# A change to a kernel

A Trainium2 kernel in raw Bass. Each change is traced through the code before it is run; then its result is given, and at the end why.

## The inputs

From the reference program:

~~~python
kernel_name = 'mk_decoder_postln_d1_seqx_r4_be1f2b'
~~~

The reference program's inputs, by name, type and shape:

~~~text
x: float32 [16, 128, 256]
ctx_1024: float32 [16, 128, 256]
L0_attn_Wq: float32 [256, 256]
L0_attn_bq: float32 [256]
L0_attn_Wk: float32 [256, 256]
L0_attn_bk: float32 [256]
L0_attn_Wv: float32 [256, 256]
L0_attn_bv: float32 [256]
L0_attn_Wo: float32 [256, 256]
L0_attn_bo: float32 [256]
L0_attn_ln_g: float32 [256]
L0_attn_ln_b: float32 [256]
L0_xattn_Wq: float32 [256, 256]
L0_xattn_bq: float32 [256]
L0_xattn_Wk: float32 [256, 256]
L0_xattn_bk: float32 [256]
L0_xattn_Wv: float32 [256, 256]
L0_xattn_bv: float32 [256]
L0_xattn_Wo: float32 [256, 256]
L0_xattn_bo: float32 [256]
L0_ffn_wg1: float32 [256, 64]
L0_ffn_bg1: float32 [64]
L0_ffn_wg2: float32 [64, 8]
L0_ffn_w_in: float32 [8, 256, 512]
L0_ffn_w_out: float32 [8, 512, 256]
~~~

## The kernel

This version passes the check below. Parts that the changes do not touch are left out, as marked.

~~~python
from contextlib import ExitStack
import numpy as np
import concourse.bass as bass
from concourse import mybir
f32 = mybir.dt.float32
f16 = mybir.dt.float16
bf16 = mybir.dt.bfloat16
ACT = mybir.ActivationFunctionType
ALU = mybir.AluOpType
AX = mybir.AxisListType
NB, S, D = 16, 128, 256
NH, DH = 16, 16
NE, HID, G = 8, 512, 64
P = 128
KC = D // P
HC = HID // P
WSCALE = 256.0
# ... lines 18 to 23 left out
HALVES = 2
TW = HALVES * P
UNITS = (2 * NB * S + NE * (P - 1)) // P
SMALL = NE + (UNITS - NE) % 2
BIG = (UNITS - SMALL) // HALVES
MAXT = BIG + SMALL
WHOLE = [-(-(2 * S * seen - NE * (TW - 1)) // TW) for seen in EDGE[1:]]
FULL, MID = WHOLE[0], WHOLE[-1]
NX = 7
NW = 5
CAP = NB * S + TW
RW = D + 8
# ... lines 36 to 42 left out
def decoder_layer(nc, x, ctx, wpack, rows, vecs, wg1, bg1, wg2, w_in, w_out, out):
# ... lines 44 to 46 left out
    with es:
# ... lines 48 to 75 left out
        QV = pair("QV", [P, 2 * D])
# ... lines 77 to 86 left out
        QKT = pair("QKT", [P, 2 * KC, P])
        ST = pair("ST", [P, KC, P])
        OT = pair("OT", [P, KC, P])
# ... lines 90 to 93 left out
        R = pair("R", [P, 2, D])
        R1, R2 = ([r[:, k, :] for r in R] for k in range(2))
        X1 = pair("X1", [P, D])
        X1T = pair("X1T", [P, KC, P])
        K2 = pair("K2", [P, KC, P])
        V2 = pair("V2", [P, NH, 32])
# ... lines 100 to 107 left out
        NT = pair("NT", [P, 2, KC, P])
        O2T = [t[:, 0, :, :] for t in NT]
        REC = sb("REC", [P, NB, RW])
        X2T = pair("X2T", [P, KC, P])
# ... lines 112 to 114 left out
        TX = [rows_all[:].rearrange("p b d -> p (b d)")[:, HALVES * RW * k:HALVES * RW * (k + 1)]
# ... lines 116 to 129 left out
        second = sb("second", [P, NB])
# ... lines 131 to 141 left out
        before = sb("before", [P, P], f16)
# ... lines 143 to 162 left out
        dest = sb("dest", [P, 2, NB], mybir.dt.int32)
# ... lines 164 to 167 left out
        gate = free[:, 216:216 + 4 * MAXT].rearrange("p (t v f) -> p t v f", v=2, f=HALVES)
# ... lines 169 to 187 left out
        HF = [scratch[:, 1024 * k:1024 * k + 1024].rearrange("p (h t) -> p h t", h=HC) for k in range(2)]
        HH = [t[:].bitcast(f16).rearrange("p (h t) -> p h t", h=HC) for t in QV]
        HL = [t[:].rearrange("p k d -> p (k d)").bitcast(f16).rearrange("p (h t) -> p h t", h=HC) for t in R]
        Y = [t[:].rearrange("p c t -> p (c t)").rearrange("p (f d) -> p f d", f=HALVES) for t in QKT]
# ... lines 192 to 196 left out
        bank = [es.enter_context(nc.psum_tensor(f"bank{i}", [P, 512], f32)) for i in range(8)]
        def chunks(t, n, w=P):
            return t[:, 0:n * w].rearrange("p (c w) -> p c w", c=n)
# ... lines 200 to 236 left out
        s_tld = [sem(f"s_tld{k}") for k in range(NX)]
        s_tT, s_tTh, s_tTl = sem("s_tT"), sem("s_tTh"), sem("s_tTl")
        s_wt = [sem(f"s_wt{k}") for k in range(NW)]
        s_y, s_tables = sem("s_y"), sem("s_tables")
        s_yld = [sem(f"s_yld{g}") for g in range(NB // GT)]
        s_blank = sem("s_blank")
        s_ewh, s_ewl, s_up, s_hf = sem("s_ewh"), sem("s_ewl"), sem("s_up"), sem("s_hf")
        s_hh, s_hl, s_dn = sem("s_hh"), sem("s_hl"), sem("s_dn")
        s_put = [[sem(f"s_put{k}{f}") for f in range(HALVES)] for k in range(2)]
# ... lines 246 to 255 left out
        def halves(t):
            return HALVES if t < BIG else 1
        def upto(t):
            return HALVES * min(t, BIG) + max(t - BIG, 0)
# ... lines 260 to 263 left out
        def split3(pe, dst, a_h, a_l, b_h, b_l, n=KC):
# ... lines 265 to 283 left out
        def _(sp):
# ... lines 285 to 307 left out
            sp.dma_start(rows_of(slice(NE * CAP, NE * CAP + TW)), blanks).then_inc(s_spare, 16)
# ... lines 309 to 325 left out
            def tile_load(t, first=None):
                if t >= NX:
                    sp.wait_ge(s_y, upto(t - NX + 1))
                if t == BIG:
                    sp.wait_ge(s_tables, NG + 2)
                n = halves(t)
                first = first_of(t) if first is None else first
                sp.dma_start(TX[t % NX][:, 0:n, :], rows_of(bass.ds(first, n * P), n)).then_inc(s_tld[t % NX], 16)
# ... lines 334 to 337 left out
            sp.wait_ge(s_tables, 1)
# ... lines 339 to 343 left out
            sp.wait_ge(s_tables, 2)
# ... lines 345 to 352 left out
            sp.wait_ge(s_tables, 3)
# ... lines 354 to 357 left out
            sp.wait_ge(s_tables, NG + 1)
            def tile_weights(t):
# ... lines 360 to 363 left out
                if k >= NW:
                    sp.wait_ge(s_dn, t - NW + 1)
# ... lines 366 to 378 left out
            for f in range(HALVES):
                for r in range(2):
                    sp.wait_ge(s_put[r][f], 16 * put_of(r, f))
# ... lines 382 to 391 left out
        def _(pool):
# ... lines 393 to 399 left out
            for p in range(2):
                pool.memset(NM[p][:], 0.0).then_inc(s_cst, 1)
                pool.memset(V2[p][:], 0.0).then_inc(s_cst, 1)
# ... lines 403 to 429 left out
            pool.iota(spare_i[:], [[TW, MAXT], [P, HALVES]], base=0, channel_multiplier=1).then_inc(s_cst, 1)
# ... lines 431 to 438 left out
            def norm(n, p, b, src, dst, signal):
# ... lines 440 to 442 left out
                pool.tensor_scalar(dst, src, mv[n][p][:, 0:1], rstd[n][p][:], ALU.subtract, ALU.mult).then_inc(signal, 1)
            def scatter(n):
# ... lines 445 to 448 left out
                pool.indirect_dma_start(bkt, bass.IndirectOffsetOnAxis(ap=dest[:, k, b:b + 1], axis=0), REC[:, b, :], None)\
                    .then_inc(s_scat[group(b)], 16)
            def emit(step, b, p, half):
                if step == "qs":
# ... lines 453 to 455 left out
                    pool.tensor_tensor(QS[p][:].rearrange("p (h d) -> p h d", h=NH),
                                       QV[p][:, 0:D].rearrange("p (h d) -> p h d", h=NH),
                                       qmax[p][:].unsqueeze(2).to_broadcast([P, NH, DH]),
                                       ALU.subtract).then_inc(s_qs, 1)
                if step == "qn":
                    pool.wait_ge(s_qrec, b + 1)
                    pool.tensor_tensor(QE[p][:].rearrange("p (h d) -> p h d", h=NH),
                                       QE[p][:].rearrange("p (h d) -> p h d", h=NH),
                                       qrec[p][:].unsqueeze(2).to_broadcast([P, NH, DH]),
                                       ALU.mult).then_inc(s_qn, 1)
# ... lines 466 to 472 left out
                if step == "pw0":
# ... lines 474 to 476 left out
                if step == "n1":
# ... lines 478 to 480 left out
                    norm(1, p, b, R1[p], X1[p][:], s_x1)
                if step == "x1b":
# ... lines 483 to 490 left out
                if step == "nr":
                    pool.wait_ge(s_cstb, 6)
                    pool.wait_ge(s_nt, b + 1)
                    pool.tensor_scalar(NT[p][:, 1, :, :], NT[p][:, 1, :, :], -1.0, 2.0, ALU.mult, ALU.add).then_inc(s_two, 1)
                    pool.wait_ge(s_two, b + 1)
                    pool.tensor_tensor(O2T[p], O2T[p], NT[p][:, 1, :, :], ALU.mult).then_inc(s_o2T, 1)
                if step in ("pw1", "pw2"):
                    power(int(step[-1]), p, b)
                if step == "n2":
                    norm(2, p, b, R2[p], REC[:, b, 0:D], s_x2)
                if step == "sc":
# ... lines 502 to 506 left out
                if step == "past_nat":
                    pool.wait_ge(s_nat, 4 * b + 4)
                if step == "past_pv":
                    pool.wait_ge(s_pv, 4 * b + 4)
                if step == "past_mT":
                    pool.wait_ge(s_mT, b + 1)
# ... lines 513 to 520 stand in the diff
                pool.wait_ge(s_home, t + 1)
                for f in range(halves(t)):
                    pool.wait_ge(s_y, upto(t) + f + 1)
                    pool.nop(nofuse=True)
                    pool.indirect_dma_start(parts, bass.IndirectOffsetOnAxis(ap=home[:, t, f:f + 1], axis=0),
                                            Y[t % 2][:, f, :], None).then_inc(s_put[t % 2][f], 16)
            for t in range(MAXT):
                put(t)
            def sum_of_choices(g):
                rows = slice(GT * g, GT * g + GT)
                pool.wait_ge(s_yld[g], 32)
                pool.tensor_tensor(rows_all[:, rows, :], PT[0][:, rows, :], PT[1][:, rows, :], ALU.add).then_inc(s_fadd, 1)
            for g in range(NB // GT):
                rows = slice(GT * g, GT * g + GT)
# ... lines 535 to 539 left out
        def _(act):
            act.preload_act_table_set("natural_log_exp_and_others")
            def weights_high(q):
                cols = (slice(0, 512), slice(512, 768), slice(768, 1280))[q]
                act.wait_ge(s_w_ld[q], 16)
                act.activation(wh[:, :, cols], stage[:, :, cols], ACT.Copy, scale=PSCALE).then_inc(s_wsp_h, 1)
            weights_high(0)
            def gate_hidden(lo, hi):
# ... lines 548 to 551 left out
                act.activation(pairs, pairs, ACT.Gelu,
                               bias=bg1_c[:], scale=2.0).then_inc(s_gg, 1)
            def copy(dst, src, signal, scale=1.0):
                act.activation(dst, src, ACT.Copy, scale=scale).then_inc(signal, 1)
            def tile_high(t):
                act.wait_ge(s_tT, t + 1)
                if t >= 2:
# ... lines 559 to 564 stand in the diff
                    if past(b, 2):
                        act.wait_ge(s_qv_ps, b - 1)
                        act.wait_ge(s_k_ps, b - 1)
                        act.wait_ge(s_kv_ps, b - 1)
                    copy(XCTh[p][:], chunks(bank[B_XC], 2 * KC), s_xcTh)
                if step == "wh":
                    weights_high(b)
                if step == "gw":
                    act.wait_ge(s_vec_ld, 16)
                    act.wait_ge(s_fold_ps, BO_PS)
                    for c in range(KC):
                        act.activation(wf[:, c, FO:FO + D], wf[:, c, FO:FO + D], ACT.Copy,
                                       scale=vec[:, VG + c:VG + c + 1]).then_inc(s_wo_fold, 1)
                if step == "ke":
# ... lines 579 to 582 left out
                    for c in range(KC):
                        act.activation(KE[p][:, c, :], bank[B_KK][:, c * P:(c + 1) * P], ACT.Exp,
                                       bias=knb[p][:, c:c + 1], scale=1.0 / PSCALE,
# ... lines 586 to 591 left out
                if step == "qkT":
# ... lines 593 to 595 left out
                    copy(QKT[p][:], chunks(bank[B_QK], 2 * KC), s_qkT)
                if step == "OT":
# ... lines 598 to 600 left out
                    copy(OT[p][:], chunks(bank[B_O], KC), s_oT)
                if step == "X1T":
# ... lines 603 to 605 left out
                    copy(X1T[p][:], chunks(bank[B_X1], KC), s_x1sb)
                if step == "K2":
# ... lines 608 to 610 left out
                    for c in range(KC):
                        act.activation(K2[p][:, c, :], bank[B_KV][:, c * P:(c + 1) * P], ACT.Identity,
                                       bias=vec[:, VK2 + c:VK2 + c + 1], scale=1.0 / PSCALE).then_inc(s_k2, 1)
                if step == "V2":
# ... lines 615 to 617 left out
                    copy(V2[p][:].rearrange("p (i q) w -> p i (q w)", q=2).rearrange("p i (x d) -> p i x d", d=DH)[:, :, 0:4:3, :],
                         bank[B_KV][:, D:2 * D].rearrange("p (i q d) -> p i q d", q=2, d=DH), s_v2, 1.0 / PSCALE)
                if step == "QM0":
# ... lines 621 to 623 left out
                    for q in range(2):
                        act.activation(QM[p][:, 0, q, :], bank[B_Q2][:, 0:P], ACT.Identity,
                                       bias=bq2m[:, q, 0:1], scale=mask2[:, q:q + 1]).then_inc(s_qm0, 1)
                if step == "MTc":
# ... lines 628 to 631 left out
                if step[:-1] == "ex":
# ... lines 633 to 636 left out
                    act.activation(EX[p][:, u, :, :], chunks(bank[SC_BANK[u]], 4), ACT.Exp, scale=DH ** -0.5)\
                       .then_inc(s_ex, 1)
                if step == "lns":
                    act.wait_ge(s_pv, 4 * b + 4)
                    act.activation(LS[p][:], bank[B_PV][:, D:2 * D].rearrange("p (c t) -> p c t", c=KC), ACT.Ln).then_inc(s_ln, 1)
                if step == "rec":
# ... lines 643 to 645 left out
                    act.activation(RS[p][:], LS[p][:], ACT.Exp, scale=-1.0).then_inc(s_rec, 1)
                if step == "gelu":
                    gate_hidden(EDGE[b], EDGE[b + 1])
                if step == "forth":
                    act.preload_act_table(ACT.Gelu)
                if step == "back":
                    act.preload_act_table_set("natural_log_exp_and_others")
                if step == "exps":
                    act.wait_ge(s_off, b + 1)
                    rows = slice(EDGE[b], EDGE[b + 1])
                    act.activation(LE[:, rows, :], L[:, rows, :], ACT.Exp).then_inc(s_le, 1)
                if step == "second":
                    act.wait_ge(s_gap, b + 1)
                    rows = slice(EDGE[b], EDGE[b + 1])
                    act.activation(second[:, rows], gap[:, rows], ACT.Exp).then_inc(s_second, 1)
                if step == "lcp":
                    act.wait_ge(s_l_ps, 1)
                    copy(LG[:].rearrange("p b e -> p (b e)"), LGP[0], s_lcp)
                if step == "pcp":
                    act.wait_ge(s_cnt_ps, 1)
# ... lines 666 to 671 stand in the diff
                        act.wait_ge(s_gh, b // 2)
                    copy(X2T[p][:], chunks(bank[B_X2], KC), s_x2sb)
                if step == "gcp" and b % 2:
                    act.wait_ge(s_gh, half + 1)
                    if b >= EARLY:
                        act.wait_ge(s_l_ps, 1)
                    copy(GG[:, half % (EARLY // 2), :], bank[B_GH][:, 0:P], s_gcp)
                if step == "ewh" and b >= 1:
                    e, q = (b - 1) // 2, (b - 1) % 2
                    act.wait_ge(s_ewld[q], 16 * (e + 1))
                    act.activation(EW_v[:, e, 0, q, :], EWF[q], ACT.Copy, scale=WSCALE).then_inc(s_ewh, 1)
            pipeline("XCTh:0 wh:1 XCTh:1 wh:2 qe:0 ke:0 gw:0 qkT:0 qe:1 ke:1 OT:0 K2:0 V2:0 XCTh:2 qkT:1 X1T:0 qe:2 ke:2 OT:1 QM0:0 ewh:1",
                     "ex0/4 ex1/4 ex2/4 ex3/4 XCTh/0 qkT/1 X2T/6 K2/2 X1T/2 MTc/3 V2/2 lns/4 rec/4 ewh/1 "
# ... lines 685 to 713 stand in the diff
            for f in range(HALVES):
                for r in range(2):
                    act.wait_ge(s_put[r][f], 16 * put_of(r, f))
            for g in range(NB // GT):
                act.dma_start(PT[1][:, GT * g:GT * g + GT, :],
                              parts[SPARE + NB * S:SPARE + 2 * NB * S].rearrange("(s b) d -> s b d", b=NB)[:, GT * g:GT * g + GT, :])\
                   .then_inc(s_yld[g], 16)
            for b in range(NB):
                if b % GT == 0:
                    act.wait_ge(s_fnm, b // GT + 1)
                act.activation(rows_all[:, b, :], rows_all[:, b, :], ACT.Identity, scale=frs[:, b:b + 1],
                               bias=fnm[:, b:b + 1]).then_inc(s_fy, 1)
        @block.vector
        def _(dve):
# ... lines 728 to 732 left out
            def weights_low(q):
                dve.wait_ge(s_wsp_h, q + 1)
                cols = (slice(0, 512), slice(512, 768), slice(768, 1280))[q]
                for c in range(KC):
                    dve.scalar_tensor_tensor(wl[:, c, cols], stage[:, c, cols], PSCALE, wh[:, c, cols],
                                             ALU.mult, ALU.subtract).then_inc(s_wsp_l, 1)
# ... lines 739 to 744 left out
            def wo_middle():
                dve.wait_ge(s_fold_ps, MEAN_PS)
                for c in range(KC):
                    dve.tensor_tensor(wf[:, c, FO:FO + D], wf[:, c, FO:FO + D], bank[B_AO][:, D:2 * D], ALU.subtract)\
                       .then_inc(s_folded, 1)
            def masks():
                dve.wait_ge(s_cstb, 6)
                small(dve.tensor_reduce(mask2[:], blockmask[:, 0:P:DH].rearrange("p (a q) -> p q a", q=2), AX.X, ALU.add))
                for q in range(2):
                    small(dve.tensor_scalar(bq2m[:, q, :], vec[:, VQ2:VQ2 + KC], mask2[:, q:q + 1], None, ALU.mult))
            def constants():
                dve.wait_ge(s_cstb, 12)
                small(dve.tensor_copy(along[:], along_i[:]))
                small(dve.tensor_scalar(steps[:], along[:], float(TW), None, ALU.mult))
                small(dve.tensor_scalar(ecap[:], along[:, 0:NE], float(CAP), None, ALU.mult))
                small(dve.tensor_scalar(down8[:], along[:, 0:NE], -1.0, float(NE), ALU.mult, ALU.add))
# ... lines 761 to 763 left out
            def stats(n, p, b, src):
# ... lines 765 to 772 left out
                dve.tensor_scalar(veps[n][p][:], mv[n][p][:, 1:2], grow, grow * EPS, ALU.mult, ALU.add).then_inc(s_ve[n], 1)
            groups = [slice(EDGE[g], EDGE[g + 1]) for g in range(NG)]
            def wide(t):
                return t.unsqueeze(2).to_broadcast([P, t.shape[1], NE])
            def choice(g, k):
# ... lines 778 to 789 left out
                small(dve.tensor_tensor(score[:, rows, :], score[:, rows, :],
                                        down8[:].unsqueeze(1).to_broadcast([P, n, NE]), ALU.mult))
                small(dve.tensor_reduce(mark, score[:, rows, :], AX.X, ALU.max))
                small(dve.tensor_tensor(sel[:, k, rows, :], score[:, rows, :], wide(mark), ALU.is_equal))
                if k == 0:
                    small(dve.scalar_tensor_tensor(rest[:, rows, :], sel[:, 0, rows, :], -1e30, logits, ALU.mult, ALU.add))
                    dve.tensor_tensor(L[:, rows, :], logits, wide(highest[:, 0, rows]), ALU.subtract).then_inc(s_off, 1)
                else:
                    dve.tensor_tensor(selh[:, rows, :], sel[:, 0, rows, :], sel[:, 1, rows, :], ALU.add).then_inc(s_sel, 1)
                    dve.tensor_tensor(gap[:, rows], highest[:, 1, rows], highest[:, 0, rows], ALU.subtract).then_inc(s_gap, 1)
            def first_gate(g):
# ... lines 801 to 804 left out
                small(dve.tensor_scalar(REC[:, rows, RG], lrec[:, rows], 1.0 / WSCALE, None, ALU.mult))
            def second_gate(g):
                rows = groups[g]
                dve.wait_ge(s_second, g + 1)
                dve.tensor_tensor(REC[:, rows, RG + 1], second[:, rows], REC[:, rows, RG], ALU.mult).then_inc(s_rec_ok, 1)
            def destinations(g):
# ... lines 811 to 819 left out
                small(dve.tensor_tensor(spick[:, :, rows, :], sel[:, :, rows, :],
                                        at_row[:, rows, :].unsqueeze(1).to_broadcast([P, 2, n, NE]), ALU.mult))
# ... lines 822 to 824 left out
                dve.tensor_copy(dest[:, :, rows], dest_f[:, :, rows]).then_inc(s_dest, 1)
# ... lines 826 to 831 left out
            def starts(first):
                small(dve.tensor_tensor(ahead[:], lower[:], ntile[:].unsqueeze(1).to_broadcast([P, NE, NE]), ALU.mult))
# ... lines 834 to 836 left out
            def tables_experts(lo, hi, n, hit):
# ... lines 838 to 841 left out
                small(dve.tensor_scalar(down_f[:, lo:hi], texp_f[:, lo:hi], -1.0, float(NE), ALU.mult, ALU.add))
                small(dve.tensor_scalar(texp[:, lo:hi], texp_f[:, lo:hi], float(NE - 1), None, ALU.min))
            def tables(lo, hi, part=None):
                n = hi - lo
                hit = passed[:, lo:hi, :] if lo else passed0[:]
                rows = halves(lo) * P
                if part != 1:
                    tables_experts(lo, hi, n, hit)
                if part == 0:
                    return
                small(dve.scalar_tensor_tensor(origin[:, 0:NE], start[:], -float(rows), ecap[:], ALU.mult, ALU.add))
                if lo:
                    small(dve.scalar_tensor_tensor(origin[:, 0:NE], used[:], float(TW), origin[:, 0:NE], ALU.mult, ALU.add))
                small(dve.tensor_tensor(hit, along[:, 0:NE + 1].unsqueeze(1).to_broadcast([P, n, NE + 1]),
                                        texp_f[:, lo:hi].unsqueeze(2).to_broadcast([P, n, NE + 1]), ALU.is_equal))
                small(dve.tensor_tensor(hit, hit,
                                        origin[:].unsqueeze(1).to_broadcast([P, n, NE + 1]), ALU.mult))
                small(dve.tensor_reduce(base_f[:, lo:hi], hit, AX.X, ALU.add))
                small(dve.scalar_tensor_tensor(base_f[:, lo:hi], along[:, lo:hi], float(rows), base_f[:, lo:hi],
                                               ALU.mult, ALU.add))
                dve.tensor_scalar(base[:, lo:hi], base_f[:, lo:hi], float(NE * CAP), None, ALU.min).then_inc(s_tables, 1)
            def take(limit):
                small(dve.tensor_scalar(room[:], start[:], -1.0, float(limit), ALU.mult, ALU.add))
                small(dve.tensor_scalar(room[:], room[:], 0.0, None, ALU.max))
                small(dve.tensor_tensor(room[:], room[:], ntile[:], ALU.min))
            def whole_tiles(g, part):
                first = WHOLE[g - 1] if g else 0
                if part == 0:
                    over_steps(total[:] if g else PLC[:, EARLY, :], 1, ALU.is_ge)
                    if g:
                        small(dve.tensor_tensor(ntile[:], ntile[:], used[:], ALU.subtract))
                    starts(first)
                if part in (1, 2):
                    tables(first, WHOLE[g], part - 1)
                if part == 3:
                    take(WHOLE[g])
                    if g:
                        small(dve.tensor_tensor(used[:], used[:], room[:], ALU.add))
                    else:
                        small(dve.tensor_copy(used[:], room[:]))
            def big_tiles(part):
                if part == 0:
                    whole_tiles(NG - 1, 3)
                    over_steps(total[:], 0, ALU.is_gt)
                if part == 1:
                    small(dve.tensor_copy(odd[:], ntile[:]))
                    small(dve.tensor_scalar(total[:], total[:], float(P), None, ALU.subtract))
                    over_steps(total[:], 0, ALU.is_gt)
                    small(dve.tensor_tensor(odd[:], odd[:], ntile[:], ALU.add))
                    small(dve.tensor_tensor(ntile[:], ntile[:], used[:], ALU.subtract))
                if part == 2:
                    starts(MID)
                    small(dve.tensor_scalar(start[:], start[:], float(BIG), None, ALU.min))
                    small(dve.tensor_scalar(room[:], start[:], -1.0, float(BIG), ALU.mult, ALU.add))
                    small(dve.tensor_tensor(ntile[:], ntile[:], room[:], ALU.min))
                    small(dve.tensor_tensor(big[:], used[:], ntile[:], ALU.add))
                if part == 3:
                    tables(MID, BIG, 0)
                if part == 4:
                    tables(MID, BIG, 1)
            def small_tiles(part):
                if part == 0:
                    small(dve.tensor_copy(used[:], big[:]))
                    small(dve.scalar_tensor_tensor(ntile[:], big[:], -2.0, odd[:], ALU.mult, ALU.add))
                    starts(BIG)
                if part == 1:
                    tables(BIG, MAXT, 0)
                if part == 2:
                    tables(BIG, MAXT, 1)
            def tables_of_round(t):
                if t < 5:
                    big_tiles(t)
                elif t < 8:
                    small_tiles(t - 5)
            def tile_low(t):
                dve.wait_ge(s_tTh, t + 1)
                if t >= 2:
                    dve.wait_ge(s_up, t - 1)
                n = halves(t) * P
                dve.tensor_tensor(TXl[t % 2][:, :, 0:n], chunks(bank[7 - t % 2], KC, n), TXh[t % 2][:, :, 0:n], ALU.subtract)\
                   .then_inc(s_tTl, 1)
            def whose(t):
                n = halves(t)
                rows = TX[t % NX][:, 0:n, :]
                small(dve.tensor_scalar(mine[:, 0:n, :], rows[:, :, RB:RB + 2], down_f[:, t:t + 1], None, ALU.is_equal))
                small(dve.tensor_tensor(picked[:, :, 0:n, :], rows[:, :, RG:RG + 4].rearrange("p f (v k) -> p v f k", v=2),
# ... lines 928 to 933 stand in the diff
                    dve.wait_ge(s_xcTh, b + 1)
                    dve.tensor_tensor(XCTl[p][:], chunks(bank[B_XC], 2 * KC), XCTh[p][:], ALU.subtract).then_inc(s_xcTl, 1)
                if step == "wl":
                    weights_low(b)
                if step == "bofold":
                    bo_fold()
# ... lines 940 to 945 left out
                if step == "qvsb":
# ... lines 947 to 952 left out
                    dve.scalar_tensor_tensor(QV[p][:], bank[B_QV][:, :], 1.0 / PSCALE, rowb[:, RQV:RQV + 2 * D],
                                             ALU.mult, ALU.add).then_inc(s_qv_sb, 1)
                if step == "kmax":
# ... lines 956 to 958 left out
                    dve.tensor_reduce(kmax[p][:], chunks(bank[B_KK], KC), AX.X, ALU.max).then_inc(s_km, 1)
                    dve.wait_ge(s_km, 2 * b + 1)
                    dve.scalar_tensor_tensor(kmax[p][:], kmax[p][:], 1.0 / PSCALE, vec[:, VK:VK + KC],
                                             ALU.mult, ALU.add).then_inc(s_km, 1)
# ... lines 963 to 965 left out
                    dve.tensor_tensor(knb[p][:], vec[:, VK:VK + KC], kmax[p][:], ALU.subtract).then_inc(s_knb, 1)
# ... lines 967 to 981 left out
                if step == "STm":
# ... lines 983 to 986 left out
                    for c in range(KC):
                        dve.scalar_tensor_tensor(ST[p][:, c, :], bank[B_ST][:, c * P:(c + 1) * P],
                                                 krec[p][:, c:c + 1], blockmask[:], ALU.mult, ALU.mult)\
                           .then_inc(s_st, 1)
                if step == "s0":
                    dve.wait_ge(s_o_ps, b + 1)
                    stats(0, p, b, bank[B_S0][:, 0:D])
                if step == "R1":
# ... lines 995 to 999 left out
                    dve.scalar_tensor_tensor(R1[p], bank[B_AO][:, 0:D], rstd[0][p][:], XB[p][:], ALU.mult, ALU.add)\
                       .then_inc(s_r1, 1)
                if step == "s1":
# ... lines 1003 to 1007 left out
                    stats(1, p, b, R1[p])
                if step == "QM1":
# ... lines 1010 to 1012 left out
                    for q in range(2):
                        dve.tensor_scalar(QM[p][:, 1, q, :], bank[B_Q2B][:, 0:P], mask2[:, q:q + 1],
                                          bq2m[:, q, 1:2], ALU.mult, ALU.add).then_inc(s_qm1, 1)
                if step[:-1] == "mx":
# ... lines 1017 to 1020 left out
                    dve.tensor_reduce(NM[p][:, u, 0:4], chunks(bank[NAT_BANK[u]], 4), AX.X, ALU.max,
                                      negate=True).then_inc(s_mx, 1)
                if step == "O2T":
# ... lines 1024 to 1026 left out
                    dve.tensor_tensor(NT[p][:].rearrange("p h c t -> p h (c t)"),
                                      bank[B_PV][:, :].rearrange("p (h n) -> p h n", h=2),
                                      RS[p][:].rearrange("p c t -> p (c t)").unsqueeze(1).to_broadcast([P, 2, D]),
                                      ALU.mult).then_inc(s_nt, 1)
                if step == "R2":
# ... lines 1032 to 1035 left out
                    dve.tensor_tensor(R2[p], bank[B_AO2][:, 0:D], XR[b % 4], ALU.add).then_inc(s_r2, 1)
                if step == "ewl" and b >= 1:
                    e, q = (b - 1) // 2, (b - 1) % 2
                    dve.wait_ge(s_ewh, b)
                    dve.scalar_tensor_tensor(EW_v[:, e, 1, q, :], EWF[q], WSCALE, EW_v[:, e, 0, q, :],
                                             ALU.mult, ALU.subtract).then_inc(s_ewl, 1)
                if step == "s2":
                    dve.wait_ge(s_r2, b + 1)
                    stats(2, p, b, R2[p])
                if step == "nr":
                    dve.wait_ge(s_nt, b + 1)
                    dve.tensor_scalar(NT[p][:, 1, :, :], NT[p][:, 1, :, :], -1.0, 2.0, ALU.mult, ALU.add).then_inc(s_two, 1)
                    dve.wait_ge(s_two, b + 1)
                    dve.tensor_tensor(O2T[p], O2T[p], NT[p][:, 1, :, :], ALU.mult).then_inc(s_o2T, 1)
                if step == "n1":
# ... lines 1051 to 1054 left out
                    dve.tensor_scalar(X1[p][:], R1[p], mv[1][p][:, 0:1], rstd[1][p][:], ALU.subtract, ALU.mult).then_inc(s_x1, 1)
                if step == "n2":
                    dve.wait_ge(s_rs[2], b + 1)
                    dve.wait_ge(s_x2, b)
                    dve.tensor_scalar(REC[:, b, 0:D], R2[p], mv[2][p][:, 0:1], rstd[2][p][:], ALU.subtract, ALU.mult).then_inc(s_x2, 1)
                if step in ("choice1", "choice2"):
                    choice(b, int(step[-1]) - 1)
                if step == "gate1":
                    first_gate(b)
                if step == "gate2":
                    second_gate(b)
                if step == "dest":
                    destinations(b)
                if step[:5] == "whole":
                    whole_tiles(int(step[5]), b)
                if step == "low":
# ... lines 1071 to 1128 stand in the diff
            def shift_rows(g):
                rows = slice(GT * g, GT * g + GT)
                dve.wait_ge(s_frs, g + 1)
                dve.scalar_tensor_tensor(fnm[:, rows], fmv[:, rows, 0], -1.0, frs[:, rows], ALU.mult, ALU.mult)\
                   .then_inc(s_fnm, 1)
            for g in range(NB // GT):
                rows = slice(GT * g, GT * g + GT)
# ... lines 1136 to 1151 left out
        def _(pe):
            def w(t, col, width):
                return lambda c: t[:, c, col:col + width]
            def feature_major(dst, col, th, tl):
                for f in range(KC):
                    last = split3(pe, dst[:, f * P:(f + 1) * P],
# ... lines 1158 to 1160 left out
            def token_major(dst, col, width, th, tl):
                return split3(pe, dst, lambda c: th[:, c, :], lambda c: tl[:, c, :],
                              w(wh, col, width), w(wl, col, width))
            def full(dst, a, b):
                for c in range(KC):
                    last = pe.matmul(dst, a(c), b(c), start=(c == 0), stop=(c == KC - 1))
                return last
            def turn(dst, src, n):
                for c in range(n):
                    last = pe.transpose(dst[:, c * P:(c + 1) * P], src(c), ident[:])
                return last
            def through(signal, each, part, at):
# ... lines 1173 to 1176 left out
                pe.wait_ge(signal, each * at + part)
# ... lines 1178 to 1181 left out
            def gate_logits(lo, hi, signal):
# ... lines 1183 to 1188 left out
                if signal:
                    last.then_inc(s_l_ps, 1)
            def count(dst, b, n, start, stop):
                return pe.matmul(dst.rearrange("p (r e) -> p r e", e=NE), ones[:], selh[:, b, :].unsqueeze(1).to_broadcast([P, n, NE]),
# ... lines 1193 to 1206 left out
            def rows32(u):
                return slice(32 * u, 32 * u + 32)
            def tile_turn(t):
                pe.wait_ge(s_tld[t % NX], 16 * (t // NX + 1))
                if t >= 2:
                    pe.wait_ge(s_tTl, t - 1)
                n = halves(t)
                for f in range(n):
                    for c in range(KC):
                        last = pe.transpose(bank[7 - t % 2][:, (c * n + f) * P:(c * n + f + 1) * P],
                                            TX[t % NX][:, f, c * P:(c + 1) * P], ident[:])
                last.then_inc(s_tT, 1)
            def expert_of(t):
                if t in WHOLE:
                    pe.wait_ge(s_tables, 2 + WHOLE.index(t))
                return pe.value_load(texp[0:1, t:t + 1], min_val=0, max_val=NE - 1)
            def of_expert(t, e, lo, part):
                return WT[(t - BIG) % NW][:, lo, part, :] if t >= BIG else EW_v[:, e, lo, part, :]
            def up(t, e, hs=range(HC)):
                pe.wait_ge(s_tTl, t + 1)
                if t >= 2:
                    pe.wait_ge(s_hf, upto(t - 1))
                    pe.wait_ge(s_hh, upto(t - 1))
                n = halves(t)
                hc = HC // n
                if t >= BIG:
                    pe.wait_ge(s_wt[(t - BIG) % NW], 16 * ((t - BIG) // NW + 1))
                wi_h, wi_l = (of_expert(t, e, lo, 0).rearrange("p (k h) -> p k h", k=KC) for lo in range(2))
                for h in hs:
                    last = split3(pe, bank[2 * (t % 2) + h // hc][:, h % hc * n * P:(h % hc + 1) * n * P],
                                  lambda c: wi_h[:, c, h * P:(h + 1) * P], lambda c: wi_l[:, c, h * P:(h + 1) * P],
                                  lambda c: TXh[t % 2][:, c, 0:n * P], lambda c: TXl[t % 2][:, c, 0:n * P])
# ... lines 1239 to 1245 stand in the diff
                    pe.wait_ge(s_y, upto(t - 1))
                wo_h, wo_l = (of_expert(t, e, lo, 1).rearrange("p (k d) -> p k d", k=HC) for lo in range(2))
                for h in range(HC):
                    for i, (a, b) in enumerate(((HH, wo_h), (HH, wo_l), (HL, wo_h))):
                        for f in range(n):
# ... lines 1251 to 1260 stand in the diff
                first = counted and b == 0
                if step == "xcT":
                    if first:
                        pe.wait_ge(s_cstb, 1)
                    pe.wait_ge(s_xld[p], 8 * b + 16 - 8 * p)
                    pe.wait_ge(s_cld[p], 8 * b + 16 - 8 * p)
# ... lines 1267 to 1270 left out
                    turn(bank[B_XC], lambda c: XC[p][:, c, :], 2 * KC).then_inc(s_xcT, 1)
# ... lines 1272 to 1306 left out
                if step == "kv2":
# ... lines 1308 to 1316 left out
                if step == "qk":
# ... lines 1318 to 1325 left out
                    turn(bank[B_QK], lambda c: QE[p][:, c * P:(c + 1) * P], KC)
                    turn(bank[B_QK][:, D:2 * D], lambda c: KE[p][:, c, :], KC).then_inc(s_qk_ps, 1)
                if step == "st":
# ... lines 1329 to 1337 left out
                if step == "oT":
# ... lines 1339 to 1351 left out
                if step == "ao":
# ... lines 1353 to 1359 left out
                    full(bank[B_AO][:, 0:D], lambda c: OT[p][:, c, :], lambda c: wf[:, c, FO:FO + D]).then_inc(s_ao_ps, 1)
                if step == "x1T":
# ... lines 1362 to 1366 left out
                    turn(bank[B_X1], lambda c: X1[p][:, c * P:(c + 1) * P], KC).then_inc(s_x1T, 1)
                if step == "q2":
# ... lines 1369 to 1377 left out
                    for f in range(KC):
                        last = full(bank[(B_Q2, B_Q2B)[f]][:, 0:P], lambda c: wf[:, c, FQ2 + f * P:FQ2 + (f + 1) * P],
                                    lambda c: X1T[p][:, c, :])
                    last.then_inc(s_q2_ps, 1)
                if step == "nat":
# ... lines 1383 to 1401 left out
                if step == "mT":
# ... lines 1403 to 1411 left out
                if step == "sc":
# ... lines 1413 to 1433 left out
                    for c in range(KC):
                        for u in range(4):
                            last = pe.matmul(bank[SC_BANK[u]][:, 2 * c * P:2 * (c + 1) * P], K2[p][rows32(u), c, :],
# ... lines 1437 to 1440 left out
                if step == "pv":
# ... lines 1442 to 1447 left out
                    for c in range(KC):
                        for q in range(2):
                            for u in range(4):
                                pe.matmul(bank[B_PV][rows32(u), c * P:(c + 1) * P], V2[p][:, 8 * c + 2 * u + q, :],
# ... lines 1452 to 1458 left out
                if step == "ao2":
# ... lines 1460 to 1464 left out
                    full(bank[B_AO2][:, 0:D], lambda c: O2T[p][:, c, :], lambda c: wf[:, c, FO2:FO2 + D]).then_inc(s_ao2, 1)
                if step == "x2T":
# ... lines 1467 to 1473 left out
                    turn(bank[B_X2], lambda c: REC[:, b, c * P:(c + 1) * P], KC).then_inc(s_x2T, 1)
                if step == "gh" and b % 2:
# ... lines 1476 to 1481 left out
                    for c in range(KC):
                        for q in range(2):
                            last = pe.matmul(bank[B_GH][G * q:G * q + G, 0:P], wg1_f[:, c, :], X2T[q][:, c, :],
                                             start=(c == 0), stop=(c == KC - 1))
                    last.then_inc(s_gh, 1)
                if step == "lg":
# ... lines 1488 to 1491 left out
                        pe.wait_ge(s_sel, b)
                    gate_logits(EDGE[b], EDGE[b + 1], True)
                if step == "cnt":
                    if b == 0:
                        pe.wait_ge(s_ex, 4 * 13)
# ... lines 1497 to 1533 stand in the diff
    a = {k: np.asarray(v) for k, v in inputs.items()}
    def chunked(m):
        return m.reshape(-1, P, m.shape[-1]).transpose(1, 0, 2)
    order = ["attn_Wq", "attn_Wv", "attn_Wk", "attn_Wo", "xattn_Wq", "xattn_Wk", "xattn_Wv", "xattn_Wo"]
    wpack = chunked(np.concatenate([a["L0_" + n].T for n in order], axis=1))
# ... lines 1539 to 1541 left out
    arrays = {
# ... lines 1543 to 1551 left out
        "w_out": a["L0_ffn_w_out"].reshape(NE, HC, P, D).transpose(0, 2, 1, 3),
# ... lines 1553 to 1561 left out
~~~

## The check

Each version is built for the chip and then run in the instruction-level simulator with its race detector on. The run must end, and the outputs must be finite and agree with the reference within bounds. A version can fail by a data race, a semaphore race, a deadlock, NaN or inf, wrong values, a read of memory that it has not written, or a refusal by the build. The simulator fills memory that was never written with NaN and refuses most reads of bytes that still belong to an earlier tile.

## Change 1, to the kernel above

~~~diff
--- before.py
+++ after.py
@@ -513,8 +513,8 @@
             pipeline("qs:0 xb:0 qn:0 qs:1 xb:1 qn:1 pw0:0 n1:0 qs:2 xb:2 x1b:0",
                      "pw0/2 qn/1 n1/2 xb/0 x1b/2 n2/5 nr/4 qs/0", emit,
                      "pw0:13 qn:14 n1:13 xb:15 x1b:13 n2:10 nr:11 qs:15 "
-                     "pw0:14 qn:15 n1:14 x1b:14 n2:11 sc:0 sc:1 nr:12 sc:2 pw0:15 sc:3 sc:4 "
-                     "pw1:15 sc:5 sc:6 x1b:15 pw2:12 sc:7 sc:8 sc:9 sc:10 sc:11 sc:12 pw2:13 sc:13 sc:14 sc:15 "
+                     "pw0:14 qn:15 n1:14 x1b:14 n2:11 nr:12 pw0:15 sc:0 sc:1 sc:2 sc:3 "
+                     "pw1:15 sc:4 sc:5 x1b:15 pw2:12 sc:6 sc:7 sc:8 sc:9 sc:10 sc:11 sc:12 pw2:13 sc:13 sc:14 sc:15 "
                      "pw2:14 sc:16 sc:17 sc:18 sc:19 pw2:15 "
                      "sc:20 sc:21 sc:22 sc:23 sc:24 sc:25 sc:26 sc:27 sc:28 sc:29 sc:30 sc:31")
             def put(t):
@@ -559,6 +559,17 @@
                     act.wait_ge(s_up, t - 1)
                 n = halves(t) * P
                 copy(TXh[t % 2][:, :, 0:n], chunks(bank[7 - t % 2], KC, n), s_tTh)
+            def hidden(t):
+                act.wait_ge(s_up, t + 1)
+                if t >= 2:
+                    act.wait_ge(s_hl, upto(t - 1))
+                    act.wait_ge(s_dn, t - 1)
+                n = halves(t)
+                hc = HC // n
+                for g in range(n):
+                    for dst, signal in ((HF, s_hf), (HH, s_hh)):
+                        act.activation(dst[t % 2][:, hc * g:hc * g + hc, 0:n * P], chunks(bank[2 * (t % 2) + g], hc, n * P),
+                                       ACT.Gelu, scale=2.0 / WSCALE).then_inc(signal, 1)
             def emit(step, b, p, half):
                 if step == "XCTh":
                     act.wait_ge(s_xcT, b + 1)
@@ -666,6 +677,8 @@
                     copy(PLC[:].rearrange("p b e -> p (b e)"), PLP[0], s_pcp)
                 if step == "high":
                     tile_high(b)
+                if step == "hid":
+                    hidden(b)
                 if step == "X2T":
                     act.wait_ge(s_x2T, b + 1)
                     if past(b, 2):
@@ -685,29 +698,14 @@
                           "gcp/6 OT/1 qe/0 ke/0 QM0/2", emit,
                      "ex0:11 ex1:11 ex2:11 ex3:11 XCTh:15 qkT:14 X2T:9 K2:13 X1T:13 MTc:12 V2:13 lns:11 rec:11 forth:0 gcp:9 gelu:0 OT:14 back:0 lcp:0 "
                      "qe:15 ke:15 QM0:13 "
-                     "ex0:12 ex1:12 ex2:12 ex3:12 qkT:15 exps:0 second:0 ewh:14 pcp:0 X2T:10 K2:14 X1T:14 MTc:13 V2:14 lns:12 rec:12 OT:15 "
+                     "ex0:12 qkT:15 ex1:12 ex2:12 ex3:12 exps:0 second:0 ewh:14 pcp:0 X2T:10 K2:14 X1T:14 MTc:13 V2:14 lns:12 rec:12 OT:15 "
                      "QM0:14 ewh:15 "
                      "ex0:13 ex1:13 ex2:13 ex3:13 K2:15 X2T:11 lns:13 rec:13 gcp:11 X1T:15 MTc:14 V2:15 ewh:16 QM0:15 "
                      "ex0:14 ex1:14 ex2:14 ex3:14 MTc:15 lns:14 rec:14 ex0:15 X2T:12 ex1:15 ex2:15 ex3:15 "
                      "X2T:13 lns:15 rec:15 forth:1 gcp:13 gelu:1 back:1 X2T:14 exps:1 second:1 X2T:15 forth:2 gcp:15 gelu:2 high:0 "
-                     "exps:2 second:2 high:1")
-            act.preload_act_table(ACT.Gelu)
-            def hidden(t):
-                act.wait_ge(s_up, t + 1)
-                if t >= 2:
-                    act.wait_ge(s_hl, upto(t - 1))
-                    act.wait_ge(s_dn, t - 1)
-                n = halves(t)
-                hc = HC // n
-                for g in range(n):
-                    for dst, signal in ((HF, s_hf), (HH, s_hh)):
-                        act.activation(dst[t % 2][:, hc * g:hc * g + hc, 0:n * P], chunks(bank[2 * (t % 2) + g], hc, n * P),
-                                       ACT.Gelu, scale=2.0 / WSCALE).then_inc(signal, 1)
-            hidden(0)
-            for t in range(MAXT):
-                if t == FULL - 1:
-                    tile_high(FULL)
-                if t + 2 < MAXT and t + 2 != FULL:
+                     "exps:2 second:2 high:1 forth:3 hid:0 high:2 hid:1 hid:2 high:3 high:4 hid:3")
+            for t in range(FULL, MAXT):
+                if t + 2 < MAXT:
                     tile_high(t + 2)
                 if t + 1 < MAXT:
                     hidden(t + 1)
@@ -928,6 +926,25 @@
                                         mine[:, 0:n, :].unsqueeze(1).to_broadcast([P, 2, n, 2]), ALU.mult))
                 small(dve.tensor_reduce(gate[:, t, :, 0:n], picked[:, :, 0:n, :], AX.X, ALU.add))
                 dve.tensor_tensor(home[:, t, 0:n], gate[:, t, 1, 0:n], spare_f[:, t, 0:n], ALU.max).then_inc(s_home, 1)
+            def hidden_low(t):
+                n = halves(t)
+                hc = HC // n
+                for g in range(n):
+                    part = slice(hc * g, hc * g + hc)
+                    dve.wait_ge(s_hf, upto(t) + g + 1)
+                    dve.wait_ge(s_hh, upto(t) + g + 1)
+                    if t >= 2:
+                        dve.wait_ge(s_dn, t - 1)
+                    dve.tensor_tensor(HL[t % 2][:, part, 0:n * P], HF[t % 2][:, part, 0:n * P], HH[t % 2][:, part, 0:n * P],
+                                      ALU.subtract).then_inc(s_hl, 1)
+            def gated(t):
+                dve.wait_ge(s_dn, t + 1)
+                for f in range(halves(t)):
+                    if t >= 2:
+                        dve.wait_ge(s_put[t % 2][f], 16 * (t // 2))
+                    dve.scalar_tensor_tensor(Y[t % 2][:, f, :], bank[4 + t % 2][:, f * D:(f + 1) * D],
+                                             gate[:, t, 0, f:f + 1], TX[t % NX][:, f, 0:D],
+                                             ALU.mult, ALU.add).then_inc(s_y, 1)
             def emit(step, b, p, half):
                 first = isinstance(b, int) and b == 0
                 if step == "XCTl":
@@ -1071,58 +1088,30 @@
                     tile_low(b)
                 if step == "whose":
                     whose(b)
+                if step == "hlow":
+                    hidden_low(b)
+                if step == "gated":
+                    gated(b)
+                if step == "round":
+                    tables_of_round(b)
             pipeline("XCTl:0 wl:1 consts:0 qvsb:0 qmax:0 kmax:0 bofold:0 XCTl:1 wl:2 qsum:0 krec:0 qvsb:1 qmax:1 kmax:1 womid:0 masks:0 STm:0 qsum:1 krec:1 s0:0 R1:0 s1:0 XCTl:2 STm:1 qvsb:2 qmax:2 kmax:2 qsum:2 krec:2 s0:1 R1:1 s1:1 QM1:0",
                      "mx0/3 mx1/3 mx2/3 mx3/3 XCTl/0 R2/5 s2/5 ewl/2 STm/1 O2T/4 qvsb/0 qmax/0 s0/1 kmax/0 "
                           "QM1/2 R1/1 qsum/0 s1/1 krec/0", emit,
                      "mx0:12 mx1:12 mx2:12 mx3:12 XCTl:15 R2:10 s2:10 ewl:13 STm:14 O2T:11 qvsb:15 qmax:15 s0:14 kmax:15 QM1:13 R1:14 "
                      "qsum:15 s1:14 krec:15 "
-                     "mx0:13 choice1:0 choice2:0 mx1:13 mx2:13 mx3:13 R2:11 s2:11 STm:15 dest:0 gate1:0 gate2:0 O2T:12 s0:15 ewl:14 "
-                     "QM1:14 R1:15 s1:15 "
+                     "mx0:13 choice1:0 mx1:13 choice2:0 R2:11 STm:15 s2:11 mx2:13 mx3:13 s0:15 O2T:12 QM1:14 R1:15 s1:15 "
+                     "dest:0 gate1:0 gate2:0 ewl:14 "
                      "mx0:14 n1:15 mx1:14 mx2:14 mx3:14 R2:12 s2:12 O2T:13 nr:13 QM1:15 whole0:0 n2:12 mx0:15 mx1:15 mx2:15 "
                      "mx3:15 R2:13 s2:13 ewl:15 O2T:14 nr:14 n2:13 ewl:16 R2:14 s2:14 whole0:1 whole0:2 whole0:3 O2T:15 nr:15 n2:14 R2:15 s2:15 "
                      "choice1:1 choice2:1 n2:15 dest:1 gate1:1 gate2:1 low:0 "
-                     "choice1:2 whole1:0 choice2:2 low:1 whole1:1 dest:2 gate1:2 gate2:2 whole1:2 whose:0 whose:1")
-            def hidden_low(t):
-                n = halves(t)
-                hc = HC // n
-                for g in range(n):
-                    part = slice(hc * g, hc * g + hc)
-                    dve.wait_ge(s_hf, upto(t) + g + 1)
-                    dve.wait_ge(s_hh, upto(t) + g + 1)
-                    if t >= 2:
-                        dve.wait_ge(s_dn, t - 1)
-                    dve.tensor_tensor(HL[t % 2][:, part, 0:n * P], HF[t % 2][:, part, 0:n * P], HH[t % 2][:, part, 0:n * P],
-                                      ALU.subtract).then_inc(s_hl, 1)
-            def gated(t):
-                dve.wait_ge(s_dn, t + 1)
-                for f in range(halves(t)):
-                    if t >= 2:
-                        dve.wait_ge(s_put[t % 2][f], 16 * (t // 2))
-                    dve.scalar_tensor_tensor(Y[t % 2][:, f, :], bank[4 + t % 2][:, f * D:(f + 1) * D],
-                                             gate[:, t, 0, f:f + 1], TX[t % NX][:, f, 0:D],
-                                             ALU.mult, ALU.add).then_inc(s_y, 1)
-            hidden_low(0)
-            whole_tiles(1, 3)
-            for t in range(MAXT):
-                if t == FULL - 1:
-                    tile_low(FULL)
-                    whose(FULL)
-                    gated(t)
-                    tile_low(FULL + 1)
-                    whose(FULL + 1)
-                    hidden_low(FULL)
-                    tables_of_round(t)
-                    continue
-                if t + 2 < MAXT and t + 2 != FULL:
+                     "choice1:2 whole1:0 choice2:2 low:1 hlow:0 whole1:1 dest:2 gate1:2 gate2:2 whole1:2 low:2 hlow:1 whose:0 gated:0 whose:1 whole1:3 whose:2 hlow:2 gated:1 whole2:0 whole2:1 whole2:2 "
+                     "round:0 low:3 round:1 whose:3 gated:2 low:4 whose:4 hlow:3 round:2")
+            for t in range(FULL, MAXT):
+                if t + 2 < MAXT:
                     tile_low(t + 2)
-                if t == 0:
-                    whole_tiles(2, 0)
                 if t + 1 < MAXT:
                     hidden_low(t + 1)
-                if t == 0:
-                    whole_tiles(2, 1)
-                    whole_tiles(2, 2)
-                if t + 2 < MAXT and t + 2 != FULL:
+                if t + 2 < MAXT:
                     whose(t + 2)
                 gated(t)
                 tables_of_round(t)
@@ -1239,7 +1228,6 @@
                 if HC - 1 in hs:
                     last.then_inc(s_up, 1)
             def down(t, e):
-                loaded = None
                 n = halves(t)
                 pe.wait_ge(s_hl, upto(t + 1))
                 if t >= 2:
@@ -1251,10 +1239,9 @@
                             last = pe.matmul(bank[4 + t % 2][:, f * D:(f + 1) * D], a[t % 2][:, h, f * P:(f + 1) * P],
                                              b[:, h, :], start=(h == 0 and i == 0 and f == 0),
                                              stop=(h == HC - 1 and i == 2 and f == n - 1))
-                    if h == 0 and t + 2 < BIG and t + 2 != FULL:
-                        loaded = expert_of(t + 2)
+                    if h == 0 and FULL - 1 <= t < BIG - 2:
+                        held[t + 2] = expert_of(t + 2)
                 last.then_inc(s_dn, 1)
-                return loaded
             held = {}
             def emit(step, b, p, half):
                 counted = isinstance(b, int)
@@ -1497,37 +1484,32 @@
                     counts(b)
                 if step == "turn":
                     tile_turn(b)
+                if step == "expert":
+                    pe.wait_ge(s_tables, 1)
+                    held[b] = expert_of(b)
                 if step == "upa":
-                    pe.wait_ge(s_tables, 1)
                     pe.wait_ge(s_ewl, 2 * NE)
-                    held[b] = expert_of(b)
                     up(b, held[b], range(0, HC // 2))
                 if step == "upb":
                     up(b, held[b], range(HC // 2, HC))
+                if step == "down":
+                    down(b, held[b])
                 if step == "cntpre":
                     counts_of_earlier(b)
             pipeline("xcT:0 qv:0 kk:0 xcT:1 bo:0 bo2:0 qv:1 kk:1 qk:0 mean:0 kv2:0 st:0 oT:0 ao:0 xcT:2 qk:1 st:1 qv:2 kk:2 x1T:0 oT:1 ao:1 q2:0 kv2:1 nat:0",
                      "xcT/0 qk/1 ao2/5 x1T/2 x2T/6 pv/4 mT/3 st/1 qv/0 gh/6 oT/1 kk/0 q2/2 ao/1 sc/3 nat/2 "
                          "kv2/1", emit,
                      "xcT:15 qk:14 ao2:10 x1T:13 x2T:9 pv:11 gh:9 mT:12 st:14 qv:15 oT:14 kk:15 lg:0 q2:13 ao:14 sc:12 nat:13 qk:15 kv2:14 "
-                     "ao2:11 x1T:14 cnt:0 x2T:10 pv:12 mT:13 st:15 oT:15 q2:14 ao:15 sc:13 nat:14 kv2:15 "
+                     "ao2:11 x1T:14 cnt:0 st:15 x2T:10 oT:15 pv:12 mT:13 q2:14 ao:15 sc:13 nat:14 kv2:15 "
                      "x2T:11 ao2:12 pv:13 gh:11 mT:14 x1T:15 q2:15 sc:14 nat:15 ao2:13 pv:14 mT:15 sc:15 x2T:12 ao2:14 x2T:13 pv:15 "
-                     "cntpre:1 gh:13 ao2:15 lg:1 x2T:14 cnt:1 x2T:15 gh:15 turn:0 cntpre:2 lg:2 upa:0 cnt:2 turn:1 upb:0")
-            e, e_next = held[0], expert_of(1)
-            for t in range(MAXT):
-                if t == FULL - 1:
-                    tile_turn(FULL)
-                    e_next = expert_of(FULL)
-                    e_after = down(t, e)
-                    tile_turn(FULL + 1)
-                    up(FULL, e_next)
-                    e, e_next = e_next, e_after
-                    continue
-                if t + 2 < MAXT and t + 2 != FULL:
+                     "cntpre:1 gh:13 ao2:15 lg:1 x2T:14 cnt:1 x2T:15 gh:15 turn:0 cntpre:2 expert:0 lg:2 upa:0 upb:0 turn:1 cnt:2 expert:1 "
+                     "turn:2 upa:1 upb:1 expert:2 down:0 upa:2 upb:2 down:1 turn:3 expert:3 down:2 turn:4 upa:3 upb:3")
+            for t in range(FULL, MAXT):
+                if t + 2 < MAXT:
                     tile_turn(t + 2)
                 if t + 1 < MAXT:
-                    up(t + 1, e_next)
-                e, e_next = e_next, down(t, e)
+                    up(t + 1, held.get(t + 1))
+                down(t, held.get(t))
 def kernel(**inputs):
     import concourse.bacc as bacc
     from concourse.bass_utils import run_bass_kernel_spmd
~~~

### Trace

1. The diff, in order.
   - Pool: `sc:0`, `sc:1`, `sc:2` move behind `nr:12` and `pw0:15`; the other scatters keep their sequence.
   - ACT: `hidden` becomes step `hid`. `qkT:15` moves between `ex0:12` and `ex1:12`. The first tiles run as `forth:3 hid:0 high:2 hid:1 hid:2 high:3 high:4 hid:3`, and the loop starts at FULL.
   - DVE: `hidden_low`, `gated` and `tables_of_round` become steps. The row with `mx*:13` is reordered, the tail is unrolled by name, and `hlow:0` now precedes `dest:2`.
   - PE `down`: it stores into `held[t + 2]` instead of returning `loaded`.
   - PE: steps `expert` and `down` appear. `st:15` and `oT:15` move up, `upb:0` and `turn:1` precede `cnt:2`, and the loop starts at FULL.

2. Constants. UNITS = (4096 + 1016)//128 = 39, SMALL = 8 + 31 % 2 = 9, BIG = 15, MAXT = 24. WHOLE is ceil((256·seen − 2040)/256) = seen − 7. EDGE is left out. `lg:0` follows `x2T:9` and `lg:1` follows `x2T:13`, which suggests EDGE = 0, 10, 14, 16, so WHOLE = 3, 7, 9 and FULL = 3. The unrolled tails cover tiles 0 to 2 with 3 and 4 primed, which fits.

3. Is every tile still handled once on ACT? `high:0` to `high:4` and `hid:0` to `hid:3` are named. The loop at t = 3 issues high 5 and hid 4; at t = 21 high 23; at t = 22 hid 23. The removed `preload_act_table(ACT.Gelu)` returns as `forth:3`. The order equals the old one.

4. PE tiles. Turns 0 to 4, ups 0 to 3 and downs 0 to 2 are named; t = 3 gives turn 5, up 4, down 3. Is `held[4]` present? `down(2)` has FULL−1 = 2 <= 2 < 13, so it stores held[4]; t = 12 stores held[14]. Small tiles get None, and `of_expert` ignores `e` for t >= BIG. Tiles 0 to 3 come from `expert`. `expert_of(3)` waits s_tables 2, `expert_of(7)` in down(5) waits 3, and `expert_of(9)` in down(7) waits 4, which round 4 supplies.

5. The `s_tables` wait removed from `upa` now stands in `expert`, which precedes each value_load. `up` itself reads no table register source, so nothing is lost.

6. DVE table state. `whole1:3` runs `take(7)` after `whole1:2` has read `used`, and before `whole2:0` overwrites `ntile`. `whole2:0,1,2` come before `round:0`, whose first act is `take(9)`. `total` for `whole2:0` comes after `dest:2`. `whose:t` precedes `gated:t` for 0, 1 and 2. These dependencies hold.

7. Does the tail cycle?
   - `hlow:0` needs s_hf 1 and 2, from `hid:0`, behind `second:2` (s_gap 3, given by `choice2:2`) and `high:1` (s_tT 2, from `turn:1`). On PE `turn:1` follows `upb:0`, which needs s_tTl 1 from `low:0`. That closes.
   - `low:2` needs high 2, which needs turn 2 (s_tTl 1) and s_up 1. PE reaches it after `cnt:2`, whose s_sel comes from `choice2:2`.
   - `hlow:1` needs s_hf 3 and 4, from hid 1, from up 1 (s_tTl 2). `gated:0` needs s_dn 1, from down 0 (s_hl 2).
   - `hlow:2` needs hid 2, which wants s_up 3, s_hl 2 and s_dn 1; up 2 needs s_tTl 3 and s_hf 2. `gated:1` needs down 1 (s_hl 4).

8. Continuing: `low:3` needs turn 3, whose load the SP issues behind s_tables 2, posted by `whole1:2` before `low:2`. `gated:2` needs down 2, which waits s_hl 6 and s_y 2, then s_put[0] 16. Pool reaches put(0) after its scatters, which need only s_dest and friends, all earlier on DVE. `low:4` needs turn 4 (s_tTl 3), placed after down 2. `hlow:3` needs hid 3, with s_up 4 and s_dn 2. No cycle.

9. The `mx*:13` row against Pool. `R1:15` now precedes `dest:0` and its rstd comes from `pw0:15`. Would Pool stand at `sc:0` first? `pw0:15` was moved ahead of `sc:0` and `nr:12` too. `nr:12` waits s_nt 13 from `O2T:12`, ahead of `R1:15`. `pw0:15` needs `s0:15`, earlier still. `s1:15` precedes `dest:0`, and `pw1:15` follows `sc:3`. It closes.

10. ACT `qkT:15` against PE `qk:15`. PE issues `sc:12 nat:13 qk:15`. If `nat:13` waited for `ex1:12`, ACT would sit on qkT and the two would lock. The waits of `nat` and `qk` and the bank numbers are left out, so the print shows no such wait. `ex0:12` kept in front fits a bank shared with SC_BANK[0] only.

11. `st:15` now precedes `mT:13`, while `mx2:13` and `mx3:13` follow `STm:15`. A wait of `st` on mx2 would lock; its lines are left out. `oT:15` needs `STm:15`, behind `R2:11` (`ao2:11`, already issued) and `choice2:0` (logits, already out). The visible chain is satisfied.

12. PSUM in the tail. The Trainium skill says two different engines on one bank and quadrant collide. down(0) writes bank 4 with s_hl 2 met before `dest:2`, where formerly `hidden_low(0)` followed it. `turn:1` (bank 6) and `upb:0` (bank 1) no longer follow the s_sel wait of `cnt:2`. Whether PLP or LGP lies there is left out. Bank 0 (`upa:0`) was already written straight after `lg:2`, and banks 2 and 3 before any order with `dest:2`.

13. SBUF aliases. HL[0] is R[0]; its last reader `n2:14` and also `n2:15` precede `hlow:0` on DVE. HF[0] in scratch is written after s_up 1, no longer after `cnt:2`; scratch neighbours are left out. HF[0] reuse by hid 2 has s_hl 2, and HH reuse has s_dn 1. Y[0] reuse has s_put.

14. Weighing. All printed counts, tile orders and table dependencies hold. The residual risk is a bank or scratch overlap in unseen lines, met as a race, or a lock through the moved attention steps. The riskiest new access is down(0) on bank 4; its own operands are closed by `pe.wait_ge(s_hl, upto(t + 1))`. The forecast is a pass with moderate confidence.

Verdict before the run: it passes the check (chance of passing: 62 in 100).

### Result

The version passed the check.

## Why change 1 passed

A near version deadlocked:

~~~text
DeadlockException: Deadlock detected!
simulate(): machine quiescent with 5 timeline(s) still parked — deadlock:
  Core 0: DVE waits for PL, PL waits for DVE.
  Core 0: DVE is stuck at I-4230 (EventSemaphore, just before kernel.py:1017): s_rs0 (Sem154) is 15 and must be >= 16. PL I-1354 (TensorTensor, kernel.py:438) would add 1, but comes 7 instructions after I-1342, where PL is stuck.
  Core 0: PL is stuck at I-1342 (EventSemaphore, just before kernel.py:449): s_rec_ok (Sem200) is 0 and must be >= 1. DVE I-4256 (TensorTensor, kernel.py:807) would add 1, but comes 15 instructions after I-4230, where DVE is stuck; 2 more instructions would add to it.
[cut]
~~~

From that version to this one:

~~~diff
--- before.py
+++ after.py
@@ -514,5 +514,5 @@
                      "pw0/2 qn/1 n1/2 xb/0 x1b/2 n2/5 nr/4 qs/0", emit,
                      "pw0:13 qn:14 n1:13 xb:15 x1b:13 n2:10 nr:11 qs:15 "
-                     "pw0:14 qn:15 n1:14 x1b:14 n2:11 nr:12 sc:0 sc:1 pw0:15 sc:2 sc:3 "
+                     "pw0:14 qn:15 n1:14 x1b:14 n2:11 nr:12 pw0:15 sc:0 sc:1 sc:2 sc:3 "
                      "pw1:15 sc:4 sc:5 x1b:15 pw2:12 sc:6 sc:7 sc:8 sc:9 sc:10 sc:11 sc:12 pw2:13 sc:13 sc:14 sc:15 "
                      "pw2:14 sc:16 sc:17 sc:18 sc:19 pw2:15 "
~~~

The easiest place to break is the crossing of Pool's scatters with the last statistics step. The change moves `dest:0 gate1:0 gate2:0` on DVE behind `R1:15 s1:15`. Scatter `sc:0` needs s_rec_ok 1, which `second_gate(0)` posts through `.then_inc(s_rec_ok, 1)`. DVE needs s_rs0 at 16 before that point, and Pool posts it in `pw0:15`. The Pool string `nr:12 pw0:15 sc:0 sc:1` keeps this right.

Pool reaches `pw0:15` without any scatter. Its input comes from `s0:15`, and the preceding `nr:12` needs `O2T:12`; both stand before `R1:15` on DVE. `pw1:15` needs `s1:15`, and its rstd is first read by `n1:15`, which follows `gate2:0` on DVE, so waiting behind `sc:3` is harmless.

The near version differs only in `nr:12 sc:0 sc:1 pw0:15`. Its message shows the cycle: DVE holds at s_rs0 15 of 16, and Pool holds at s_rec_ok 0 of 1. Pool's increment comes 7 instructions after its stuck wait, DVE's 15 after its own. The DVE wait belongs to `R1:15`: its wait lines are left out, but the hunk headers put `kernel.py:1017` at the `dve.scalar_tensor_tensor(R1[p]` line, and a count of 16 is that of block 15.

Before the change, `sc:0` ahead of `pw0:15` was safe because `gate2:0` stood ahead of `s0:15` and `R1:15`. The deciding rule, that two in-order streams must not each wait for a later increment of the other, comes from the message and the code.

On a chip. No chip run of this version is shown, and a pass in the simulator leaves that open.

The trace in hindsight. Step 9 decided it: it asked "Would Pool stand at `sc:0` first?" and closed on `pw0:15` being ahead of `sc:0`, the very order the near version lacks. It did not name s_rec_ok, whose wait is in left-out lines. Step 1 leaves out that `sc:4` now follows `pw1:15` and `sc:6` follows `pw2:12`. Step 14 named down(0) on bank 4 as the riskiest access, whereas the near run shows the scatter order was the tight place.

Steps 10 to 13 left open the waits of `nat` and `st`, the homes of PLP and LGP, and the scratch neighbours; the pass settles these for the simulator only. Step 2 inferred EDGE, and step 8 took the `s_tables` 2 order of the load for tile 3 from left-out lines.

To carry over. When a step list moves a producer later on one engine (here `gate2:0` behind `R1:15`), check that the engine waiting for it has already issued everything the first engine needs before reaching that producer.
